# A change to a kernel

A Trainium2 kernel in raw Bass. Each change is traced through the code before it is run; then its result is given, and at the end why.

## The inputs

From the reference program:

~~~python
kernel_name = 'mk_xattn_ffn_d1_seqx_r8_8e9638'
~~~

The reference program's inputs, by name, type and shape:

~~~text
x: float32 [128, 64, 128]
ctx_1024: float32 [128, 64, 128]
L0_xattn_Wq: float32 [128, 128]
L0_xattn_Wk: float32 [128, 128]
L0_xattn_Wv: float32 [128, 128]
L0_ffn_router_w: float32 [128, 8]
L0_ffn_up_w: float32 [8, 128, 512]
L0_ffn_down_w: float32 [8, 512, 128]
~~~

## The kernel

This version passes the check below. Parts that the changes do not touch are left out, as marked.

~~~python
from contextlib import ExitStack
import concourse.bass as bass
from concourse import mybir
F32 = mybir.dt.float32
F32R = mybir.dt.float32r
ALU = mybir.AluOpType
ACT = mybir.ActivationFunctionType
AX = mybir.AxisListType
P = 128
HEADS = 16
TOPK = 4
EPS = 1e-5
E_BASE = 2.718281828459045
def build(nc, x, ctx_in, wq, wk, wv, router_w, up_w, down_w, out):
    NSEQ, SEQ, D = x.shape
    _, _, HID = up_w.shape
    E = router_w.shape[1]
    DH = D // HEADS
    NORM = float(DH) ** -0.5
    PAIR = 2 * SEQ
    TOK = 512
    PAIRS = TOK // PAIR
    G = NSEQ * SEQ // TOK
    S = 2
    J = HEADS // S
    PARTS = 4
    T = HEADS // 2
    CH = HID // P
    U = E * CH
    HALF = PAIRS * SEQ
    LAG = 3
    NORM1, TURN_C, V_OUT, TURN_X, K_OUT, Q_OUT, V_MOVE = 2, 2, 5, 5, 10, 13, 17
    SCORE_EVERY = 3
    EXP = SCORE_EVERY * PAIRS
    NORM2, ROUTE, W_TURN = 17, 21, 31
    OUT = 7
    NH = 4
    POOL_LOW = [slot for slot in range(1, U, 2) if not ROUTE <= slot < ROUTE + 8]
    DVE_LOW = [slot for slot in range(U) if slot not in POOL_LOW]
    assert PAIR == P and D == P and S * 2 * PARTS * DH == P and G % 2 == 0
    x_v = x.rearrange("(g r b) s d -> g (b s) r d", r=PAIRS, b=2)
    c_v = ctx_in.rearrange("(g r b) s d -> g (b s) r d", r=PAIRS, b=2)
    o_v = out.rearrange("(g r b) s d -> g (b s) r d", r=PAIRS, b=2)
    with ExitStack() as stack:
        def sb(name, shape, dt=F32):
            return stack.enter_context(nc.sbuf_tensor(name, shape, dt))
        def ps(name, shape):
            return stack.enter_context(nc.psum_tensor(name, shape, F32))
        def sem(name):
            return stack.enter_context(nc.semaphore(name))
# ... lines 51 to 59 left out
        ident = sb("ident", [P, P])
        pick = sb("pick", [P, E, P], F32R)
# ... lines 62 to 70 left out
        xn = sb("xn", [P, PAIRS, D])
        cT_hi = sb("cT_hi", [P, TOK], F32R)
# ... lines 73 to 88 left out
        x1 = sb("x1", [P, 2, PAIRS, D])
        x2_hi = sb("x2_hi", [P, 2, TOK], F32R)
        x2_lo = sb("x2_lo", [P, 2, TOK], F32R)
        wT = sb("wT", [P, 2, TOK], F32R)
        logit_max = sb("logit_max", [P, PAIRS])
        logits = sb("logits", [P, PAIRS, E])
        expert_p = sb("expert_p", [P, PAIRS, E])
# ... lines 96 to 101 left out
        w_norm = sb("w_norm", [P, PAIRS, E])
        w_round = sb("w_round", [P, PAIRS, E], F32R)
        w_split = sb("w_split", [P, PAIRS, 2, E])
        h_full = sb("h_full", [P, 2, TOK])
        w_raw = h_full[:].rearrange("p a m -> p (a m)")[:, 0:3 * D].rearrange("p (i d) -> p i d", i=3)
        h_hi = sb("h_hi", [P, NH, TOK], F32R)
        h_lo = sb("h_lo", [P, NH, TOK], F32R)
        wb = sb("wb", [P, TOK])
        prod = sb("prod", [P, 2, TOK])
        acc = sb("acc", [P, 2, TOK])
        o_sb = sb("o_sb", [P, PAIRS, D])
        p_s = ps("p_s", [P, 2, 512])
        p_t = ps("p_t", [P, 512])
        p_m = ps("p_m", [P, 512])
        p_u = ps("p_u", [P, 2, 512])
        p_y = ps("p_y", [P, 2, 512])
# ... lines 118 to 138 left out
        xn_ready = [sem(f"xn_ready_{k}") for k in (1, 2)]
        c_turned = sem("c_turned")
        x_turned = sem("x_turned")
        cT_hi_ready = sem("cT_hi_ready")
        cT_lo_ready = sem("cT_lo_ready")
        xT_hi_ready = sem("xT_hi_ready")
        xT_lo_ready = sem("xT_lo_ready")
# ... lines 146 to 172 left out
        weights_ready = sem("weights_ready")
        wT_turned = sem("wT_turned")
        round_done = sem("round_done")
        compared = sem("compared")
        wT_ready = sem("wT_ready")
        wb_made = sem("wb_made")
        wb_ready = sem("wb_ready")
        up_done = sem("up_done")
        h_full_ready = sem("h_full_ready")
        h_hi_ready = sem("h_hi_ready")
        h_hi_dve = sem("h_hi_dve")
# ... lines 184 to 187 left out
        acc_ready = sem("acc_ready")
        out_turned = sem("out_turned")
        out_ready = sem("out_ready")
        block = stack.enter_context(nc.Block())
        def f32(ap):
            return ap.bitcast(F32)
        def raw_weights():
            return probs[:].rearrange("p r h k -> p (r h k)")
        def by_group(eng, front, back, experts, drain):
            def step(g, odd, with_experts, with_back, with_front):
                for slot in range(U):
                    if with_experts:
                        experts(g, odd, slot)
                    if with_back:
                        back(g + 1, 1 - odd, slot, with_front)
                    if with_front:
                        front(g + 2, odd, slot)
# ... lines 205 to 213 left out
            drain(G)
        def low_done(eng, g, slot):
            if slot < 0:
                g, slot = g - 1, slot + U
            if slot in POOL_LOW:
                eng.wait_ge(h_lo_pool, len(POOL_LOW) * g + POOL_LOW.index(slot) + 1)
            else:
                eng.wait_ge(h_lo_ready, len(DVE_LOW) * g + DVE_LOW.index(slot) + 1)
        def begun(g, n=1):
            return not isinstance(g, int) or g >= n
        @block.sync
        def _(sp):
# ... lines 226 to 228 left out
            def spread(rows_of, placed):
                for s in range(S):
                    for b in range(2):
                        for part in range(PARTS):
                            row = 2 * PARTS * DH * s + PARTS * DH * b + DH * part
                            to, src = rows_of(s, b, part, slice(row, row + DH))
                            sp.dma_start(f32(to), f32(src[64 * s:64 * s + 64, b, :, :])).then_inc(placed, 16)
            def load_x_c(g, odd):
                if begun(g):
                    sp.wait_ge(c_turned, g)
                sp.dma_start(c_in[:], c_v[g]).then_inc(c_loaded, 16)
                if begun(g, 2):
                    sp.wait_ge(x1_ready, PAIRS * (g - 1))
                sp.dma_start(x_in[:, odd], x_v[g]).then_inc(x_loaded, 16)
# ... lines 243 to 271 left out
            def back(g, odd, slot, beside):
                pass
            def store(g):
                sp.wait_ge(out_ready, g + 1)
                sp.dma_start(o_v[g], o_sb[:]).then_inc(stored, 16)
            def experts(g, odd, slot):
                if slot == OUT + 1 and begun(g):
                    store(g - 1)
            def drain(g):
                store(g - 1)
                sp.wait_ge(stored, 16 * G)
            by_group(sp, front, back, experts, drain)
        @block.gpsimd
        def _(pool):
            sel = probs[:, 0, :, :].rearrange("p h k -> p (h k)").rearrange("p (e m) -> p e m", e=E)
            nc.gpsimd.memset(ident[:], 0.0).then_inc(pool_const, 1)
            nc.gpsimd.memset(earlier[:], 1.0).then_inc(pool_const, 1)
            nc.gpsimd.memset(sel, 0.0).then_inc(pool_const, 1)
            nc.gpsimd.memset(minus_half[:], -0.5)
            nc.gpsimd.memset(e_base[:], E_BASE).then_inc(pool_const, 1)
            pool.wait_ge(pool_const, 4)
            nc.gpsimd.affine_select(out=ident[:], in_=ident[:], compare_op=ALU.not_equal, fill=1.0, base=0,
                                    pattern=[[-1, P]], channel_multiplier=1).then_inc(pool_const, 1)
            nc.gpsimd.affine_select(out=earlier[:], in_=earlier[:], compare_op=ALU.is_gt, fill=0.0, base=0,
                                    pattern=[[1, E], [-1, E]], channel_multiplier=0).then_inc(pool_const, 1)
            nc.gpsimd.affine_select(out=sel, in_=sel, compare_op=ALU.not_equal, fill=1.0, base=0,
                                    pattern=[[-1, E], [0, P]], channel_multiplier=1).then_inc(pool_const, 1)
            pool.wait_ge(pool_const, 7)
            nc.gpsimd.affine_select(out=sel, in_=sel, compare_op=ALU.not_equal, fill=1.0, base=-E,
                                    pattern=[[-1, E], [0, P]], channel_multiplier=1).then_inc(pool_const, 1)
            def inv_root(g, k):
                pool.wait_ge(var_ready[k], g + 1)
                nc.gpsimd.tensor_tensor(rstd[:], var_eps[:], minus_half[:], ALU.pow).then_inc(rstd_ready[k], 1)
            def front(g, odd, slot):
                if slot == NORM1:
                    inv_root(g, 0)
            def back(g, odd, slot, beside):
                if slot == NORM2:
                    inv_root(g, 1)
                if ROUTE + 1 <= slot < ROUTE + 1 + 2 * PAIRS and (slot - ROUTE) % 2:
                    r = (slot - ROUTE) // 2
                    pool.wait_ge(logits_read, g + 1)
                    nc.gpsimd.tensor_tensor(expert_p[:, r, :], e_base[:], logits[:, r, :], ALU.pow).then_inc(powers, 1)
                if slot == ROUTE + 2:
                    pool.wait_ge(compared, g + 1)
                    nc.gpsimd.tensor_tensor(same[:], same[:], earlier[:].unsqueeze(1).broadcast_to([P, PAIRS, E, E]),
                                            ALU.mult).then_inc(ties_marked, 1)
                    pool.wait_ge(ties_marked, g + 1)
                    nc.gpsimd.tensor_tensor(above[:], above[:], same[:], ALU.add).then_inc(rank_in, 1)
            def add(g, odd, e):
                pool.wait_ge(prod_ready, E * g + e + 1)
                if e >= 2:
                    pool.wait_ge(acc_ready, (E - 1) * g + e - 1)
                nc.gpsimd.tensor_tensor(acc[:, odd, :], acc[:, odd, :], prod[:, e % 2, :], ALU.add).then_inc(acc_ready, 1)
            def experts(g, odd, slot):
                if slot in (0, CH) and begun(g):
                    add(g - 1, 1 - odd, E - 2 + slot // CH)
                if slot % CH == 0 and slot // CH >= 3:
                    add(g, odd, slot // CH - 2)
                if slot in POOL_LOW:
                    pool.wait_ge(h_hi_dve, U // 2 * g + slot // 2 + 1)
                    nc.gpsimd.tensor_tensor(h_lo[:, slot % NH, :], h_full[:, slot % 2, :], f32(h_hi[:, slot % NH, :]),
                                            ALU.subtract).then_inc(h_lo_pool, 1)
            def drain(g):
                add(g - 1, 1, E - 2)
                add(g - 1, 1, E - 1)
            by_group(pool, front, back, experts, drain)
        @block.scalar
        def _(act):
            def front(g, odd, slot):
                if slot == TURN_C:
                    act.wait_ge(c_turned, g + 1)
                    nc.scalar.copy(cT_hi[:], p_t[:]).then_inc(cT_hi_ready, 1)
                if slot == TURN_X:
                    act.wait_ge(x_turned, g + 1)
                    nc.scalar.copy(xT_hi[:], p_t[:]).then_inc(xT_hi_ready, 1)
                if slot == V_OUT:
                    if begun(g):
                        act.wait_ge(v_placed, 16 * 4 * g)
                    act.wait_ge(v_made, g + 1)
                    nc.scalar.activation(v_sb[:].rearrange("p r h c -> p (r h c)"), p_m[:], ACT.Relu).then_inc(v_ready, 1)
                if slot == K_OUT:
                    if begun(g):
                        act.wait_ge(k_placed, 16 * 2 * S * PARTS * g)
                    act.wait_ge(k_made, g + 1)
                    nc.scalar.activation(k_hi[:], p_t[:].rearrange("p (r b k) -> p b r k", b=2, k=SEQ),
                                         ACT.Relu).then_inc(k_hi_ready, 1)
                if slot == Q_OUT:
                    if begun(g):
                        act.wait_ge(q_placed, 16 * 2 * S * PARTS * g)
                    act.wait_ge(q_made, g + 1)
                    nc.scalar.activation(q_hi[:], p_t[:].rearrange("p (r b k) -> p b k r", b=2, k=SEQ),
                                         ACT.Relu).then_inc(q_hi_ready, 1)
            def back(g, odd, slot, beside):
                if slot == EXP:
                    for r in range(PAIRS):
                        act.wait_ge(shifted, PAIRS * g + r + 1)
                        nc.scalar.activation(probs[:, r, :, :], probs[:, r, :, :], ACT.Exp, scale=NORM).then_inc(exp_done, 1)
                if EXP + 2 <= slot < EXP + PAIRS:
                    r = slot - EXP
                    act.wait_ge(turned, PAIRS * g + r + 1)
                    act.wait_ge(av_done, PAIRS * g + r)
                    nc.scalar.copy(probsT[:].rearrange("p t m -> p (t m)"),
                                   p_s[:].rearrange("p s m -> p (s m)")).then_inc(pT_ready, 1)
                if slot == NORM2 + 2:
                    act.wait_ge(x2_turned, g + 1)
                    nc.scalar.copy(x2_hi[:, odd, :], p_t[:]).then_inc(x2_hi_ready, 1)
                if slot == W_TURN:
                    act.wait_ge(wT_turned, g + 1)
                    nc.scalar.copy(wT[0:2 * E, odd, :], p_m[0:2 * E, :]).then_inc(wT_ready, 1)
            def spread_weight(g, e):
                act.wait_ge(wb_made, E * g + e + 1)
                if e or begun(g):
                    act.wait_ge(prod_ready, E * g + e)
                nc.scalar.copy(wb[:], p_y[:, (e + 1) % 2, :]).then_inc(wb_ready, 1)
            def experts(g, odd, slot):
                if slot % CH == 1:
                    if slot > CH:
                        spread_weight(g, slot // CH - 1)
                    elif begun(g):
                        spread_weight(g - 1, E - 1)
                act.wait_ge(up_done, U * g + slot + 1)
                if slot >= 2 or begun(g):
                    low_done(act, g, slot - 2)
                nc.scalar.activation(h_full[:, slot % 2, :], p_u[:, slot % 2, :], ACT.Gelu_apprx_tanh).then_inc(h_full_ready, 1)
                if slot % 2 == 0:
                    if slot >= NH or begun(g):
                        act.wait_ge(down_done, U * g + slot - NH + 1)
                    nc.scalar.activation(h_hi[:, slot % NH, :], p_u[:, slot % 2, :], ACT.Gelu_apprx_tanh).then_inc(h_hi_ready, 1)
            def drain(g):
                spread_weight(g - 1, E - 1)
            by_group(act, front, back, experts, drain)
        @block.vector
        def _(dve):
            nc.vector.memset(f32(q_rows[:]), 0.0).then_inc(zeroed, 1)
            nc.vector.memset(v_rows[:], 0.0).then_inc(zeroed, 1)
            nc.vector.memset(f32(wT[:]), 0.0).then_inc(zeroed, 1)
            nc.vector.memset(f32(k_rows[:]), 0.0).then_inc(zeroed, 1)
            dve.wait_ge(zeroed, 4)
# ... lines 411 to 417 left out
            for i in range(3):
                w = p_m[:, i * D:(i + 1) * D]
                w = w.rearrange("p (t h d) -> p h d t", h=2, d=DH) if i == 1 else w.rearrange("p (j s d) -> p s d j", s=S, d=DH)
                to = lambda t: t[:, i, :].rearrange("p (a b c) -> p a b c", a=2, b=DH)
                nc.vector.tensor_copy(to(w_hi), w).then_inc(w_step, 1)
                dve.wait_ge(w_step, i + 1)
                nc.vector.tensor_tensor(to(w_lo), w, f32(to(w_hi)), ALU.subtract).then_inc(w_split_done, 1)
            nc.vector.tensor_copy(r_hi[:], r_raw[:]).then_inc(w_step, 1)
            dve.wait_ge(w_step, 4)
            nc.vector.tensor_tensor(r_lo[:], r_raw[:], f32(r_hi[:]), ALU.subtract).then_inc(w_split_done, 1)
            def split_weights():
                raw = raw_weights()
                for loaded, hi, lo, done in ((up_loaded, up_hi[:].rearrange("p e h -> p (e h)"), up_lo[:].rearrange("p e h -> p (e h)"), up_split),
                                             (dn_loaded, dn_hi[:].rearrange("p e c d -> p (e c d)"), dn_lo[:].rearrange("p e c d -> p (e c d)"), dn_split)):
                    dve.wait_ge(loaded, 16)
                    nc.vector.tensor_copy(hi, raw).then_inc(done, 1)
                    dve.wait_ge(done, 1)
                    nc.vector.tensor_tensor(lo, raw, f32(hi), ALU.subtract).then_inc(done, 1)
                dve.wait_ge(dn_split, 2)
            def moments(g, k, src):
                for r in range(PAIRS):
                    i = nc.vector.bn_stats(stats[:, r, :], src[:, r, :])
                i.then_inc(ln_step[k], 1)
                dve.wait_ge(ln_step[k], 2 * g + 1)
                nc.vector.memset(var_eps[:], 0.0)
                for r in range(PAIRS):
                    i = nc.vector.bn_aggr(mean_var[:, r, :], stats[:, r, :])
                i.then_inc(ln_step[k], 1)
                dve.wait_ge(ln_step[k], 2 * g + 2)
                nc.vector.tensor_scalar(var_eps[:], mean_var[:, :, 1], EPS, None, ALU.add).then_inc(var_ready[k], 1)
            def normalise(g, k, src):
                dve.wait_ge(rstd_ready[k], g + 1)
                for r in range(PAIRS):
                    i = nc.vector.tensor_scalar(xn[:, r, :], src[:, r, :], mean_var[:, r, 0:1], rstd[:, r:r + 1],
                                                ALU.subtract, ALU.mult)
                i.then_inc(xn_ready[k], 1)
            def front(g, odd, slot):
                if slot == NORM1:
                    dve.wait_ge(x_loaded, 16 * (g + 1))
                    moments(g, 0, x_in[:, odd])
                if slot == NORM1 + 1:
                    if begun(g, 2):
                        dve.wait_ge(x2_turned, g - 1)
                    normalise(g, 0, x_in[:, odd])
                if slot == TURN_C:
                    dve.wait_ge(cT_hi_ready, g + 1)
                    nc.vector.tensor_tensor(cT_lo[:], p_t[:], f32(cT_hi[:]), ALU.subtract).then_inc(cT_lo_ready, 1)
                if slot == TURN_X:
                    dve.wait_ge(xT_hi_ready, g + 1)
                    nc.vector.tensor_tensor(xT_lo[:], p_t[:], f32(xT_hi[:]), ALU.subtract).then_inc(xT_lo_ready, 1)
                if slot == K_OUT:
                    dve.wait_ge(k_hi_ready, g + 1)
# ... lines 470 to 482 left out
            def back(g, odd, slot, beside):
                if slot < EXP and slot % SCORE_EVERY < 2:
                    r = slot // SCORE_EVERY
                    sc = p_s[:].rearrange("p s (j k) -> p (s j) k", k=SEQ)
                    if slot % SCORE_EVERY == 0:
                        dve.wait_ge(scores_ready, PAIRS * g + r + 1)
                        nc.vector.tensor_reduce(row_max[:], sc, AX.X, ALU.max).then_inc(max_ready, 1)
                    else:
                        dve.wait_ge(max_ready, PAIRS * g + r + 1)
# ... lines 492 to 497 left out
                            dve.wait_ge(av_done, PAIRS * g + r)
                        nc.vector.tensor_copy(probsT[:].rearrange("p t m -> p (t m)"),
                                              p_s[:].rearrange("p s m -> p (s m)")).then_inc(pT_ready, 1)
                if slot == EXP or EXP + 1 < slot < EXP + 1 + PAIRS:
                    r = max(slot - EXP - 1, 0)
                    dve.wait_ge(av_done, PAIRS * g + r + 1)
                    o = p_m[:, 0:T * 4 * (DH + 1)].rearrange("p (t b h d) -> p b t h d", t=T, b=2, h=2)
                    inv = inv_sum[:].rearrange("p (t h) -> p t h", h=2)
                    for b in range(2):
# ... lines 507 to 516 left out
                    nc.vector.tensor_tensor(x1[:, odd, r, :], x_in[:, odd, r, :], att[:].rearrange("p h d -> p (h d)"),
                                            ALU.add).then_inc(x1_ready, 1)
                if slot == NORM2:
                    dve.wait_ge(x1_ready, PAIRS * (g + 1))
                    moments(g, 1, x1[:, odd])
                if slot == NORM2 + 1:
                    dve.wait_ge(x_turned, g + 1 + beside)
                    normalise(g, 1, x1[:, odd])
                if slot == NORM2 + 2:
                    dve.wait_ge(x2_hi_ready, g + 1)
                    nc.vector.tensor_tensor(x2_lo[:, odd, :], p_t[:], f32(x2_hi[:, odd, :]), ALU.subtract).then_inc(x2_lo_ready, 1)
                if slot == ROUTE + 1:
                    dve.wait_ge(logits_ready, g + 1)
                    lg = p_m[:, 0:PAIRS * E].rearrange("p (r e) -> p r e", e=E)
                    nc.vector.tensor_reduce(logit_max[:], lg, AX.X, ALU.max).then_inc(route_step, 1)
                    dve.wait_ge(route_step, 6 * g + 1)
                    nc.vector.tensor_tensor(logits[:], lg, logit_max[:].unsqueeze(2).broadcast_to([P, PAIRS, E]),
# ... lines 534 to 537 left out
                    own = logits[:].unsqueeze(3).broadcast_to([P, PAIRS, E, E])
                    nc.vector.tensor_tensor(above[:], other, own, ALU.is_gt)
                    nc.vector.tensor_tensor(same[:], other, own, ALU.is_equal).then_inc(compared, 1)
                if slot == ROUTE + 6:
                    dve.wait_ge(rank_in, g + 1)
                    nc.vector.tensor_reduce(rank[:], above[:], AX.X, ALU.add).then_inc(route_step, 1)
                if slot == ROUTE + 8:
                    dve.wait_ge(powers, PAIRS * (g + 1))
                    dve.wait_ge(route_step, 6 * g + 2)
                    nc.vector.scalar_tensor_tensor(out=w_sel[:].rearrange("p r e -> p (r e)"), in0=rank[:].rearrange("p r e -> p (r e)"),
                                                   scalar=TOPK - 0.5, in1=expert_p[:].rearrange("p r e -> p (r e)"),
                                                   op0=ALU.is_lt, op1=ALU.mult).then_inc(route_step, 1)
                    dve.wait_ge(route_step, 6 * g + 3)
                    nc.vector.tensor_reduce(w_sum[:], w_sel[:], AX.X, ALU.add).then_inc(route_step, 1)
                if slot == ROUTE + 9:
                    dve.wait_ge(route_step, 6 * g + 4)
                    nc.vector.reciprocal(w_inv[:], w_sum[:]).then_inc(route_step, 1)
                    dve.wait_ge(route_step, 6 * g + 5)
# ... lines 556 to 560 left out
                    nc.vector.tensor_copy(w_split[:, :, 0, :], f32(w_round[:]))
                    nc.vector.tensor_tensor(w_split[:, :, 1, :], w_norm[:], f32(w_round[:]), ALU.subtract).then_inc(weights_ready, 1)
            def weigh(g, odd, e):
                dve.wait_ge(down_done, U * g + CH * (e + 1))
                dve.wait_ge(wb_ready, E * g + e + 1)
                if e >= 3:
                    dve.wait_ge(acc_ready, (E - 1) * g + e - 2)
                elif e in (1, 2) and begun(g):
                    dve.wait_ge(acc_ready, (E - 1) * g)
                to = acc[:, odd, :] if e == 0 else prod[:, e % 2, :]
                nc.vector.tensor_tensor(to, p_y[:, e % 2, :], wb[:], ALU.mult).then_inc(prod_ready, 1)
            def residual(g, odd):
                dve.wait_ge(out_turned, g + 1)
                if begun(g):
                    dve.wait_ge(stored, 16 * g)
                nc.vector.tensor_tensor(o_sb[:].rearrange("p r d -> p (r d)"), p_t[:],
                                        x1[:, odd].rearrange("p r d -> p (r d)"), ALU.add).then_inc(out_ready, 1)
            def experts(g, odd, slot):
                first = not begun(g)
                if slot % CH == 3:
                    if slot > CH:
                        weigh(g, odd, slot // CH - 1)
                    elif not first:
                        weigh(g - 1, 1 - odd, E - 1)
                dve.wait_ge(h_full_ready, U * g + slot + 1)
                if slot % 2:
                    if slot >= NH or not first:
                        dve.wait_ge(down_done, U * g + slot - NH + 1)
                    nc.vector.tensor_copy(h_hi[:, slot % NH, :], h_full[:, slot % 2, :]).then_inc(h_hi_dve, 1)
                if slot in DVE_LOW:
                    if slot % 2:
                        dve.wait_ge(h_hi_dve, U // 2 * g + slot // 2 + 1)
                    else:
                        dve.wait_ge(h_hi_ready, U // 2 * g + slot // 2 + 1)
                    nc.vector.tensor_tensor(h_lo[:, slot % NH, :], h_full[:, slot % 2, :], f32(h_hi[:, slot % NH, :]),
                                            ALU.subtract).then_inc(h_lo_ready, 1)
                if slot == OUT and not first:
                    residual(g - 1, 1 - odd)
            def drain(g):
                weigh(g - 1, 1, E - 1)
                residual(g - 1, 1)
            by_group(dve, front, back, experts, drain)
        @block.tensor
        def _(pe):
            pe.wait_ge(w_loaded, 64)
            pe.wait_ge(pool_const, 5)
            for i in range(3):
                mm = nc.tensor.transpose(p_m[:, i * D:(i + 1) * D], w_raw[:, i, :], ident[:])
            mm.then_inc(w_turned, 1)
            pe.wait_ge(w_split_done, 4)
            def three(out, lhs_hi, lhs_lo, rhs_hi, rhs_lo, start=True, stop=True):
                nc.tensor.matmul(out, lhs_hi, rhs_hi, start=start, stop=False)
                nc.tensor.matmul(out, lhs_hi, rhs_lo, start=False, stop=False)
                return nc.tensor.matmul(out, lhs_lo, rhs_hi, start=False, stop=stop)
            def turn(bank, src):
                for r in range(4):
                    mm = nc.tensor.transpose(bank[:, r * P:(r + 1) * P], src[:, r, :], ident[:])
                return mm
            def front(g, odd, slot):
                if slot == TURN_C:
                    pe.wait_ge(c_loaded, 16 * (g + 1))
                    if begun(g, 2):
                        pe.wait_ge(x2_hi_ready, g - 1)
                        pe.wait_ge(x2_lo_ready, g - 1)
                    turn(p_t, c_in).then_inc(c_turned, 1)
                if slot == TURN_X:
                    pe.wait_ge(cT_hi_ready, g + 1)
                    pe.wait_ge(cT_lo_ready, g + 1)
                    pe.wait_ge(xn_ready[0], g + 1)
                    turn(p_t, xn).then_inc(x_turned, 1)
                if slot == V_OUT:
                    if begun(g, 2):
                        pe.wait_ge(wT_ready, g - 1)
                    for r in range(PAIRS):
                        tok = slice(r * P, (r + 1) * P)
                        mm = three(p_m[:, tok], cT_hi[:, tok], cT_lo[:, tok], w_hi[:, 1, :], w_lo[:, 1, :])
                    mm.then_inc(v_made, 1)
                if slot == K_OUT:
                    pe.wait_ge(xT_hi_ready, g + 1)
                    pe.wait_ge(xT_lo_ready, g + 1)
                    if begun(g, 3):
                        pe.wait_ge(out_ready, g - 2)
                    three(p_t[:], w_hi[:, 0, :], w_lo[:, 0, :], cT_hi[:], cT_lo[:]).then_inc(k_made, 1)
                if slot == Q_OUT:
                    pe.wait_ge(k_hi_ready, g + 1)
                    pe.wait_ge(k_lo_ready, g + 1)
                    three(p_t[:], w_hi[:, 2, :], w_lo[:, 2, :], xT_hi[:], xT_lo[:]).then_inc(q_made, 1)
            def back(g, odd, slot, beside):
                if slot < EXP and slot % SCORE_EVERY == 0:
                    r = slot // SCORE_EVERY
                    if r == 0:
                        if begun(g):
                            pe.wait_ge(pT_ready, PAIRS * g)
                        pe.wait_ge(k_placed, 16 * 2 * S * PARTS * (g + 1))
                        pe.wait_ge(q_placed, 16 * 2 * S * PARTS * (g + 1))
                    else:
                        pe.wait_ge(shifted, PAIRS * g + r)
                    for j in range(J):
                        mm = nc.tensor.matmul(p_s[:, j // 4, j % 4 * S * SEQ:(j % 4 + 1) * S * SEQ], q_rows[:, j, :, r],
                                              k_rows[:, j, :, r, :], start=True, stop=True)
                    mm.then_inc(scores_ready, 1)
                if EXP + 1 <= slot < EXP + 1 + PAIRS:
                    r = slot - EXP - 1
                    pe.wait_ge(pT_ready, PAIRS * g + r + 1)
                    if r == 0:
                        pe.wait_ge(v_placed, 16 * 4 * (g + 1))
                        if beside:
                            pe.wait_ge(v_ready, g + 2)
                    else:
                        pe.wait_ge(o_read, PAIRS * g + r)
                    vr = v_rows[:, r, :, :, :].rearrange("p b h (d t) -> p (b h) d t", t=T)
                    w = 4 * (DH + 1)
                    for t in range(T):
                        mm = nc.tensor.matmul(p_m[:, t * w:(t + 1) * w], probsT[:, t, :], vr[:, :, :, t], start=True, stop=True)
                    mm.then_inc(av_done, 1)
                if EXP <= slot < EXP + PAIRS:
                    r = slot - EXP
                    if r == 0:
                        pe.wait_ge(shifted, PAIRS * (g + 1))
                    pe.wait_ge(exp_done, PAIRS * g + r + 1)
                    for t in range(T):
                        mm = nc.tensor.transpose(p_s[:, t // 4, t % 4 * P:(t % 4 + 1) * P],
                                                 probs[:, r, 2 * t:2 * t + 2, :].rearrange("p h k -> p (h k)"), ident[:])
                    mm.then_inc(turned, 1)
                if slot == NORM2 + 2:
                    pe.wait_ge(xn_ready[1], g + 1)
                    if beside:
                        pe.wait_ge(q_hi_ready, g + 2)
                        pe.wait_ge(q_lo_ready, g + 2)
                    turn(p_t, xn).then_inc(x2_turned, 1)
                if slot == ROUTE:
                    pe.wait_ge(x2_hi_ready, g + 1)
                    pe.wait_ge(x2_lo_ready, g + 1)
                    pe.wait_ge(o_read, PAIRS * (g + 1))
                    for r in range(PAIRS):
                        tok = slice(r * P, (r + 1) * P)
                        mm = three(p_m[:, r * E:(r + 1) * E], x2_hi[:, odd, tok], x2_lo[:, odd, tok], r_hi[:], r_lo[:])
                    mm.then_inc(logits_ready, 1)
                if slot == W_TURN:
                    pe.wait_ge(weights_ready, g + 1)
                    for r in range(PAIRS):
                        mm = nc.tensor.transpose(p_m[0:2 * E, r * P:(r + 1) * P],
                                                 w_split[:, r, :, :].rearrange("p a e -> p (a e)"), ident[:])
                    mm.then_inc(wT_turned, 1)
            def down(g, unit):
                e, c = unit // CH, unit % CH
                if unit % 2:
                    pe.wait_ge(h_hi_dve, U // 2 * g + unit // 2 + 1)
                else:
                    pe.wait_ge(h_hi_ready, U // 2 * g + unit // 2 + 1)
                low_done(pe, g, unit)
                if c == 0 and (e or begun(g)):
                    pe.wait_ge(wb_ready, E * g + e)
                three(p_y[:, e % 2, :], dn_hi[:, e, c, :], dn_lo[:, e, c, :], h_hi[:, unit % NH, :], h_lo[:, unit % NH, :],
                      start=(c == 0), stop=(c == CH - 1)).then_inc(down_done, 1)
            def turn_out(g, odd):
                pe.wait_ge(acc_ready, (E - 1) * (g + 1))
                turn(p_t, acc[:, odd, :].rearrange("p (r m) -> p r m", r=PAIRS)).then_inc(out_turned, 1)
            def spread_weight(g, odd, e):
                if e == 0:
                    pe.wait_ge(wT_ready, g + 1)
                if e or begun(g):
                    pe.wait_ge(prod_ready, E * g + e)
                nc.tensor.matmul(p_y[:, (e + 1) % 2, :], pick[:, e, :], wT[:, odd, :], start=True, stop=True).then_inc(wb_made, 1)
            def experts(g, odd, slot):
                first = not begun(g)
                e, c = slot // CH, slot % CH
                if slot == 0:
                    pe.wait_ge(x2_lo_ready, g + 1)
                    pe.wait_ge(x2_hi_ready, g + 1)
                    if first:
                        pe.wait_ge(dn_split, 2)
                if slot >= 2 or not first:
                    if slot % 2:
                        pe.wait_ge(h_full_ready, U * g + slot - 1)
                    else:
                        pe.wait_ge(h_hi_ready, U // 2 * g + slot // 2)
                hid = slice(c * P, (c + 1) * P)
                three(p_u[:, slot % 2, :], up_hi[:, e, hid], up_lo[:, e, hid], x2_hi[:, odd, :], x2_lo[:, odd, :]).then_inc(up_done, 1)
                if slot >= LAG:
                    down(g, slot - LAG)
                elif not first:
                    down(g - 1, U + slot - LAG)
                if c == 0:
                    if e:
                        spread_weight(g, odd, e - 1)
                    elif not first:
                        spread_weight(g - 1, 1 - odd, E - 1)
                if slot == OUT - 1 and not first:
                    if not isinstance(g, int) or g < G - 2:
                        pe.wait_ge(xT_hi_ready, g + 3)
                        pe.wait_ge(xT_lo_ready, g + 3)
                    turn_out(g - 1, 1 - odd)
            def drain(g):
                down(g - 1, U - LAG)
                spread_weight(g - 1, 1, E - 1)
                for unit in range(U - LAG + 1, U):
                    down(g - 1, unit)
                turn_out(g - 1, 1)
            by_group(pe, front, back, experts, drain)
_INS = ['x', 'ctx_1024', 'L0_xattn_Wq', 'L0_xattn_Wk', 'L0_xattn_Wv', 'L0_ffn_router_w', 'L0_ffn_up_w', 'L0_ffn_down_w']
_OUTS = [((128, 64, 128), 'float32')]
def kernel(**inputs):
# ... lines 764 to 769 left out
    for name in _INS:
        a = _np.ascontiguousarray(inputs[name])
        arrays[f"in_{name}_dram"] = a
        args.append(nc.dram_tensor(f"in_{name}_dram", a.shape, _mybir.dt.from_np(a.dtype), kind="ExternalInput").ap())
    for i, (shape, dtype) in enumerate(_OUTS):
        dt = _mybir.dt.from_np(_np.dtype(dtype))
        args.append(nc.dram_tensor(f"out_{i}_dram", shape, dt, kind="ExternalOutput").ap())
# ... lines 777 to 780 left out
~~~

## The check

Each version is built for the chip and then run in the instruction-level simulator with its race detector on. The run must end, and the outputs must be finite and agree with the reference within bounds. A version can fail by a data race, a semaphore race, a deadlock, NaN or inf, wrong values, a read of memory that it has not written, or a refusal by the build. The simulator fills memory that was never written with NaN and refuses most reads of bytes that still belong to an earlier tile.

## Change 1, to the kernel above

~~~diff
--- before.py
+++ after.py
@@ -29,13 +29,14 @@
     U = E * CH
     HALF = PAIRS * SEQ
     LAG = 3
-    NORM1, TURN_C, V_OUT, TURN_X, K_OUT, Q_OUT, V_MOVE = 2, 2, 5, 5, 10, 13, 17
+    TURN_C, NORM1, V_OUT, TURN_X, K_OUT, Q_OUT, V_MOVE = 1, 2, 3, 8, 10, 14, 18
     SCORE_EVERY = 3
     EXP = SCORE_EVERY * PAIRS
-    NORM2, ROUTE, W_TURN = 17, 21, 31
-    OUT = 7
+    NORM2, TURN_X2, ROUTE = 18, 21, 23
+    POWERS = (25, 26, 27, 29)
+    W_TURN, OUT = 2, 6
     NH = 4
-    POOL_LOW = [slot for slot in range(1, U, 2) if not ROUTE <= slot < ROUTE + 8]
+    POOL_LOW = [slot for slot in range(1, U, 2) if slot not in POWERS] + [6, 10]
     DVE_LOW = [slot for slot in range(U) if slot not in POOL_LOW]
     assert PAIR == P and D == P and S * 2 * PARTS * DH == P and G % 2 == 0
     x_v = x.rearrange("(g r b) s d -> g (b s) r d", r=PAIRS, b=2)
@@ -89,7 +90,7 @@
         x1 = sb("x1", [P, 2, PAIRS, D])
         x2_hi = sb("x2_hi", [P, 2, TOK], F32R)
         x2_lo = sb("x2_lo", [P, 2, TOK], F32R)
-        wT = sb("wT", [P, 2, TOK], F32R)
+        wT = sb("wT", [P, TOK], F32R)
         logit_max = sb("logit_max", [P, PAIRS])
         logits = sb("logits", [P, PAIRS, E])
         expert_p = sb("expert_p", [P, PAIRS, E])
@@ -102,13 +103,13 @@
         w_norm = sb("w_norm", [P, PAIRS, E])
         w_round = sb("w_round", [P, PAIRS, E], F32R)
         w_split = sb("w_split", [P, PAIRS, 2, E])
-        h_full = sb("h_full", [P, 2, TOK])
+        h_full = sb("h_full", [P, NH, TOK])
         w_raw = h_full[:].rearrange("p a m -> p (a m)")[:, 0:3 * D].rearrange("p (i d) -> p i d", i=3)
         h_hi = sb("h_hi", [P, NH, TOK], F32R)
         h_lo = sb("h_lo", [P, NH, TOK], F32R)
         wb = sb("wb", [P, TOK])
         prod = sb("prod", [P, 2, TOK])
-        acc = sb("acc", [P, 2, TOK])
+        acc = sb("acc", [P, TOK])
         o_sb = sb("o_sb", [P, PAIRS, D])
         p_s = ps("p_s", [P, 2, 512])
         p_t = ps("p_t", [P, 512])
@@ -308,11 +309,11 @@
             def back(g, odd, slot, beside):
                 if slot == NORM2:
                     inv_root(g, 1)
-                if ROUTE + 1 <= slot < ROUTE + 1 + 2 * PAIRS and (slot - ROUTE) % 2:
-                    r = (slot - ROUTE) // 2
+                if slot in POWERS:
+                    r = POWERS.index(slot)
                     pool.wait_ge(logits_read, g + 1)
                     nc.gpsimd.tensor_tensor(expert_p[:, r, :], e_base[:], logits[:, r, :], ALU.pow).then_inc(powers, 1)
-                if slot == ROUTE + 2:
+                if slot == ROUTE + 3:
                     pool.wait_ge(compared, g + 1)
                     nc.gpsimd.tensor_tensor(same[:], same[:], earlier[:].unsqueeze(1).broadcast_to([P, PAIRS, E, E]),
                                             ALU.mult).then_inc(ties_marked, 1)
@@ -322,7 +323,7 @@
                 pool.wait_ge(prod_ready, E * g + e + 1)
                 if e >= 2:
                     pool.wait_ge(acc_ready, (E - 1) * g + e - 1)
-                nc.gpsimd.tensor_tensor(acc[:, odd, :], acc[:, odd, :], prod[:, e % 2, :], ALU.add).then_inc(acc_ready, 1)
+                nc.gpsimd.tensor_tensor(acc[:], acc[:], prod[:, e % 2, :], ALU.add).then_inc(acc_ready, 1)
             def experts(g, odd, slot):
                 if slot in (0, CH) and begun(g):
                     add(g - 1, 1 - odd, E - 2 + slot // CH)
@@ -330,7 +331,7 @@
                     add(g, odd, slot // CH - 2)
                 if slot in POOL_LOW:
                     pool.wait_ge(h_hi_dve, U // 2 * g + slot // 2 + 1)
-                    nc.gpsimd.tensor_tensor(h_lo[:, slot % NH, :], h_full[:, slot % 2, :], f32(h_hi[:, slot % NH, :]),
+                    nc.gpsimd.tensor_tensor(h_lo[:, slot % NH, :], h_full[:, slot % NH, :], f32(h_hi[:, slot % NH, :]),
                                             ALU.subtract).then_inc(h_lo_pool, 1)
             def drain(g):
                 add(g - 1, 1, E - 2)
@@ -367,18 +368,15 @@
                     for r in range(PAIRS):
                         act.wait_ge(shifted, PAIRS * g + r + 1)
                         nc.scalar.activation(probs[:, r, :, :], probs[:, r, :, :], ACT.Exp, scale=NORM).then_inc(exp_done, 1)
-                if EXP + 2 <= slot < EXP + PAIRS:
-                    r = slot - EXP
+                if EXP + 3 <= slot < EXP + 1 + PAIRS:
+                    r = slot - EXP - 1
                     act.wait_ge(turned, PAIRS * g + r + 1)
                     act.wait_ge(av_done, PAIRS * g + r)
                     nc.scalar.copy(probsT[:].rearrange("p t m -> p (t m)"),
                                    p_s[:].rearrange("p s m -> p (s m)")).then_inc(pT_ready, 1)
-                if slot == NORM2 + 2:
+                if slot == TURN_X2:
                     act.wait_ge(x2_turned, g + 1)
                     nc.scalar.copy(x2_hi[:, odd, :], p_t[:]).then_inc(x2_hi_ready, 1)
-                if slot == W_TURN:
-                    act.wait_ge(wT_turned, g + 1)
-                    nc.scalar.copy(wT[0:2 * E, odd, :], p_m[0:2 * E, :]).then_inc(wT_ready, 1)
             def spread_weight(g, e):
                 act.wait_ge(wb_made, E * g + e + 1)
                 if e or begun(g):
@@ -390,10 +388,13 @@
                         spread_weight(g, slot // CH - 1)
                     elif begun(g):
                         spread_weight(g - 1, E - 1)
+                if slot == W_TURN + 1:
+                    act.wait_ge(wT_turned, g + 1)
+                    nc.scalar.copy(wT[0:2 * E, :], p_m[0:2 * E, :]).then_inc(wT_ready, 1)
                 act.wait_ge(up_done, U * g + slot + 1)
-                if slot >= 2 or begun(g):
-                    low_done(act, g, slot - 2)
-                nc.scalar.activation(h_full[:, slot % 2, :], p_u[:, slot % 2, :], ACT.Gelu_apprx_tanh).then_inc(h_full_ready, 1)
+                if slot >= NH or begun(g):
+                    low_done(act, g, slot - NH)
+                nc.scalar.activation(h_full[:, slot % NH, :], p_u[:, slot % 2, :], ACT.Gelu_apprx_tanh).then_inc(h_full_ready, 1)
                 if slot % 2 == 0:
                     if slot >= NH or begun(g):
                         act.wait_ge(down_done, U * g + slot - NH + 1)
@@ -455,7 +456,7 @@
                 if slot == NORM1:
                     dve.wait_ge(x_loaded, 16 * (g + 1))
                     moments(g, 0, x_in[:, odd])
-                if slot == NORM1 + 1:
+                if slot == NORM1 + 3:
                     if begun(g, 2):
                         dve.wait_ge(x2_turned, g - 1)
                     normalise(g, 0, x_in[:, odd])
@@ -498,8 +499,8 @@
                             dve.wait_ge(av_done, PAIRS * g + r)
                         nc.vector.tensor_copy(probsT[:].rearrange("p t m -> p (t m)"),
                                               p_s[:].rearrange("p s m -> p (s m)")).then_inc(pT_ready, 1)
-                if slot == EXP or EXP + 1 < slot < EXP + 1 + PAIRS:
-                    r = max(slot - EXP - 1, 0)
+                if slot == EXP or EXP + 2 < slot < EXP + 2 + PAIRS:
+                    r = max(slot - EXP - 2, 0)
                     dve.wait_ge(av_done, PAIRS * g + r + 1)
                     o = p_m[:, 0:T * 4 * (DH + 1)].rearrange("p (t b h d) -> p b t h d", t=T, b=2, h=2)
                     inv = inv_sum[:].rearrange("p (t h) -> p t h", h=2)
@@ -522,7 +523,7 @@
                 if slot == NORM2 + 1:
                     dve.wait_ge(x_turned, g + 1 + beside)
                     normalise(g, 1, x1[:, odd])
-                if slot == NORM2 + 2:
+                if slot == TURN_X2:
                     dve.wait_ge(x2_hi_ready, g + 1)
                     nc.vector.tensor_tensor(x2_lo[:, odd, :], p_t[:], f32(x2_hi[:, odd, :]), ALU.subtract).then_inc(x2_lo_ready, 1)
                 if slot == ROUTE + 1:
@@ -538,10 +539,10 @@
                     own = logits[:].unsqueeze(3).broadcast_to([P, PAIRS, E, E])
                     nc.vector.tensor_tensor(above[:], other, own, ALU.is_gt)
                     nc.vector.tensor_tensor(same[:], other, own, ALU.is_equal).then_inc(compared, 1)
-                if slot == ROUTE + 6:
+                if slot == ROUTE + 5:
                     dve.wait_ge(rank_in, g + 1)
                     nc.vector.tensor_reduce(rank[:], above[:], AX.X, ALU.add).then_inc(route_step, 1)
-                if slot == ROUTE + 8:
+                if slot == ROUTE + 7:
                     dve.wait_ge(powers, PAIRS * (g + 1))
                     dve.wait_ge(route_step, 6 * g + 2)
                     nc.vector.scalar_tensor_tensor(out=w_sel[:].rearrange("p r e -> p (r e)"), in0=rank[:].rearrange("p r e -> p (r e)"),
@@ -549,7 +550,7 @@
                                                    op0=ALU.is_lt, op1=ALU.mult).then_inc(route_step, 1)
                     dve.wait_ge(route_step, 6 * g + 3)
                     nc.vector.tensor_reduce(w_sum[:], w_sel[:], AX.X, ALU.add).then_inc(route_step, 1)
-                if slot == ROUTE + 9:
+                if slot == ROUTE + 8:
                     dve.wait_ge(route_step, 6 * g + 4)
                     nc.vector.reciprocal(w_inv[:], w_sum[:]).then_inc(route_step, 1)
                     dve.wait_ge(route_step, 6 * g + 5)
@@ -567,7 +568,7 @@
                     dve.wait_ge(acc_ready, (E - 1) * g + e - 2)
                 elif e in (1, 2) and begun(g):
                     dve.wait_ge(acc_ready, (E - 1) * g)
-                to = acc[:, odd, :] if e == 0 else prod[:, e % 2, :]
+                to = acc[:] if e == 0 else prod[:, e % 2, :]
                 nc.vector.tensor_tensor(to, p_y[:, e % 2, :], wb[:], ALU.mult).then_inc(prod_ready, 1)
             def residual(g, odd):
                 dve.wait_ge(out_turned, g + 1)
@@ -586,13 +587,13 @@
                 if slot % 2:
                     if slot >= NH or not first:
                         dve.wait_ge(down_done, U * g + slot - NH + 1)
-                    nc.vector.tensor_copy(h_hi[:, slot % NH, :], h_full[:, slot % 2, :]).then_inc(h_hi_dve, 1)
+                    nc.vector.tensor_copy(h_hi[:, slot % NH, :], h_full[:, slot % NH, :]).then_inc(h_hi_dve, 1)
                 if slot in DVE_LOW:
                     if slot % 2:
                         dve.wait_ge(h_hi_dve, U // 2 * g + slot // 2 + 1)
                     else:
                         dve.wait_ge(h_hi_ready, U // 2 * g + slot // 2 + 1)
-                    nc.vector.tensor_tensor(h_lo[:, slot % NH, :], h_full[:, slot % 2, :], f32(h_hi[:, slot % NH, :]),
+                    nc.vector.tensor_tensor(h_lo[:, slot % NH, :], h_full[:, slot % NH, :], f32(h_hi[:, slot % NH, :]),
                                             ALU.subtract).then_inc(h_lo_ready, 1)
                 if slot == OUT and not first:
                     residual(g - 1, 1 - odd)
@@ -627,6 +628,8 @@
                     pe.wait_ge(cT_hi_ready, g + 1)
                     pe.wait_ge(cT_lo_ready, g + 1)
                     pe.wait_ge(xn_ready[0], g + 1)
+                    if begun(g, 3):
+                        pe.wait_ge(out_ready, g - 2)
                     turn(p_t, xn).then_inc(x_turned, 1)
                 if slot == V_OUT:
                     if begun(g, 2):
@@ -638,8 +641,6 @@
                 if slot == K_OUT:
                     pe.wait_ge(xT_hi_ready, g + 1)
                     pe.wait_ge(xT_lo_ready, g + 1)
-                    if begun(g, 3):
-                        pe.wait_ge(out_ready, g - 2)
                     three(p_t[:], w_hi[:, 0, :], w_lo[:, 0, :], cT_hi[:], cT_lo[:]).then_inc(k_made, 1)
                 if slot == Q_OUT:
                     pe.wait_ge(k_hi_ready, g + 1)
@@ -659,8 +660,8 @@
                         mm = nc.tensor.matmul(p_s[:, j // 4, j % 4 * S * SEQ:(j % 4 + 1) * S * SEQ], q_rows[:, j, :, r],
                                               k_rows[:, j, :, r, :], start=True, stop=True)
                     mm.then_inc(scores_ready, 1)
-                if EXP + 1 <= slot < EXP + 1 + PAIRS:
-                    r = slot - EXP - 1
+                if EXP + 2 <= slot < EXP + 2 + PAIRS:
+                    r = slot - EXP - 2
                     pe.wait_ge(pT_ready, PAIRS * g + r + 1)
                     if r == 0:
                         pe.wait_ge(v_placed, 16 * 4 * (g + 1))
@@ -673,8 +674,8 @@
                     for t in range(T):
                         mm = nc.tensor.matmul(p_m[:, t * w:(t + 1) * w], probsT[:, t, :], vr[:, :, :, t], start=True, stop=True)
                     mm.then_inc(av_done, 1)
-                if EXP <= slot < EXP + PAIRS:
-                    r = slot - EXP
+                if EXP + 1 <= slot < EXP + 1 + PAIRS:
+                    r = slot - EXP - 1
                     if r == 0:
                         pe.wait_ge(shifted, PAIRS * (g + 1))
                     pe.wait_ge(exp_done, PAIRS * g + r + 1)
@@ -682,7 +683,7 @@
                         mm = nc.tensor.transpose(p_s[:, t // 4, t % 4 * P:(t % 4 + 1) * P],
                                                  probs[:, r, 2 * t:2 * t + 2, :].rearrange("p h k -> p (h k)"), ident[:])
                     mm.then_inc(turned, 1)
-                if slot == NORM2 + 2:
+                if slot == TURN_X2:
                     pe.wait_ge(xn_ready[1], g + 1)
                     if beside:
                         pe.wait_ge(q_hi_ready, g + 2)
@@ -696,12 +697,6 @@
                         tok = slice(r * P, (r + 1) * P)
                         mm = three(p_m[:, r * E:(r + 1) * E], x2_hi[:, odd, tok], x2_lo[:, odd, tok], r_hi[:], r_lo[:])
                     mm.then_inc(logits_ready, 1)
-                if slot == W_TURN:
-                    pe.wait_ge(weights_ready, g + 1)
-                    for r in range(PAIRS):
-                        mm = nc.tensor.transpose(p_m[0:2 * E, r * P:(r + 1) * P],
-                                                 w_split[:, r, :, :].rearrange("p a e -> p (a e)"), ident[:])
-                    mm.then_inc(wT_turned, 1)
             def down(g, unit):
                 e, c = unit // CH, unit % CH
                 if unit % 2:
@@ -715,13 +710,13 @@
                       start=(c == 0), stop=(c == CH - 1)).then_inc(down_done, 1)
             def turn_out(g, odd):
                 pe.wait_ge(acc_ready, (E - 1) * (g + 1))
-                turn(p_t, acc[:, odd, :].rearrange("p (r m) -> p r m", r=PAIRS)).then_inc(out_turned, 1)
+                turn(p_t, acc[:].rearrange("p (r m) -> p r m", r=PAIRS)).then_inc(out_turned, 1)
             def spread_weight(g, odd, e):
                 if e == 0:
                     pe.wait_ge(wT_ready, g + 1)
                 if e or begun(g):
                     pe.wait_ge(prod_ready, E * g + e)
-                nc.tensor.matmul(p_y[:, (e + 1) % 2, :], pick[:, e, :], wT[:, odd, :], start=True, stop=True).then_inc(wb_made, 1)
+                nc.tensor.matmul(p_y[:, (e + 1) % 2, :], pick[:, e, :], wT[:], start=True, stop=True).then_inc(wb_made, 1)
             def experts(g, odd, slot):
                 first = not begun(g)
                 e, c = slot // CH, slot % CH
@@ -746,10 +741,16 @@
                         spread_weight(g, odd, e - 1)
                     elif not first:
                         spread_weight(g - 1, 1 - odd, E - 1)
-                if slot == OUT - 1 and not first:
+                if slot == W_TURN:
+                    pe.wait_ge(weights_ready, g + 1)
+                    for r in range(PAIRS):
+                        mm = nc.tensor.transpose(p_m[0:2 * E, r * P:(r + 1) * P],
+                                                 w_split[:, r, :, :].rearrange("p a e -> p (a e)"), ident[:])
+                    mm.then_inc(wT_turned, 1)
+                if slot == OUT and not first:
                     if not isinstance(g, int) or g < G - 2:
-                        pe.wait_ge(xT_hi_ready, g + 3)
-                        pe.wait_ge(xT_lo_ready, g + 3)
+                        pe.wait_ge(cT_hi_ready, g + 3)
+                        pe.wait_ge(cT_lo_ready, g + 3)
                     turn_out(g - 1, 1 - odd)
             def drain(g):
                 down(g - 1, U - LAG)
~~~

### Trace

1. The diff in order.
   - Constants: `TURN_C` 2→1, `V_OUT` 5→3, `TURN_X` 5→8, `Q_OUT` 14, `V_MOVE` 18, `NORM2` 18, new `TURN_X2` 21, `ROUTE` 23, `POWERS`, `W_TURN` 2, `OUT` 6. `POOL_LOW` gains `[6, 10]`.
   - Buffers: `wT` and `acc` lose their factor of 2; `h_full` grows from 2 to `NH` = 4 slices.
   - Pool: powers at `POWERS`; tie marking at `ROUTE + 3`; `acc[:]`; `h_full[:, slot % NH, :]`.
   - ACT: probsT copies at slots 15 and 16; x2_hi at `TURN_X2`; the wT copy moves into `experts` at slot 3; `low_done` reaches back `NH`.
   - - DVE: normalise at `NORM1 + 3`; attention output one slot later for r = 1 to 3 (r = 0 stays at `EXP`); routing steps at +5, +7, +8; new h_full index.
   - PE: the `out_ready` wait moves from `K_OUT` to `TURN_X`; turns and AV one slot later; `W_TURN` moves into `experts`; `turn_out` at slot 6 waits on cT instead of xT.

2. Space. One 512-column fp32 slice is 2 KiB per partition. `h_full` adds 4 KiB, `wT` and `acc` give back 2 KiB each, so the net is zero. `w_raw` takes the first 384 columns of the flattened `h_full` and still fits. `f32(wT[:])` in the memset remains a legal view of a 2-D tensor.

3. Front constants on PE. `TURN_C` at slot 1 runs `turn(p_t, c_in).then_inc(c_turned, 1)`. ACT then waits `c_turned` and writes `cT_hi`, incrementing `cT_hi_ready`. DVE waits on that and writes `cT_lo`, incrementing `cT_lo_ready`. Who orders PE's first read of these two? The read is in `V_OUT`: `three(p_m[:, tok], cT_hi[:, tok], cT_lo[:, tok], w_hi[:, 1, :], w_lo[:, 1, :])`. Its only wait is `pe.wait_ge(wT_ready, g - 1)` under `begun(g, 2)`.

4. Before the change both `TURN_X` and `V_OUT` were 5. PE's `front` tests `TURN_X` first, with `pe.wait_ge(cT_hi_ready, g + 1)` and `pe.wait_ge(cT_lo_ready, g + 1)`, so those waits stood ahead of `V_OUT` on the same queue. Now `TURN_X` = 8 and `V_OUT` = 3, and the waits come five slots after the read.

5. Run by hand for group 0. Setup leaves PE past `w_split_done` ≥ 4. Front slot 1: wait `c_loaded` ≥ 16, four transposes into p_t, `c_turned` = 1. Front slot 2 holds no PE work. Front slot 3: `begun(0, 2)` is false, so no wait; twelve matmuls follow at once, reading `cT_hi` and `cT_lo`. ACT may only start its copy once `c_turned` reaches 1, and DVE starts after that copy. Could another wait cover it? Earlier PE waits concern weights, constants and `c_in`, none of which follows the cT writes. The left-out part of `by_group` could place other work between slots, but no printed `back` or `experts` line in slots 1 to 3 can know of group 0's cT before that group has been fronted. Engines run independently unless a semaphore joins them, as the Trainium skill's architecture page states. Nothing orders ACT's and DVE's writes against PE's read. On group 0 the bytes are also unwritten when first read.

6. Steady trip, g + 2 = 2: `V_OUT` waits `wT_ready` ≥ 1. ACT makes that copy in `experts` slot 3, after its own `front` slot 1, so `cT_hi` is then covered by queue order. `cT_lo` comes from DVE, and `wT_ready` does not cover it: `weights_ready` was raised in the preceding pass. The race persists there for `cT_lo`.

7. `POOL_LOW`. `probs` holds 4·16·64 = 4096 values and serves as raw weights, so E·HID = 4096 and U = 32. The odd slots without 25, 27 and 29 give 13 entries, and `[6, 10]` makes 15, with index(6) = 13. Pool executes in slot order: 1, 3, 5, 6, 7, 9, 10, 11, 13, 15, 17, 19, 21, 23, 31. `low_done` for slot 6 in group 0 waits `h_lo_pool` ≥ 14, which is the completion of slot 23. PE meets it in `down(0, 6)`, issued at slot 9. Slot 23 on Pool needs `h_hi_dve` ≥ 12, hence DVE slot 23, ACT slot 23 and PE's up matmul for slot 23, all behind the blocked wait. That is a cycle: a certain hang at slot 9 of the first expert pass. The same index order would also let slot 7's wait (≥ 4) pass on slot 6's increment, but the hang comes before PE reaches `down(0, 7)`.

8. Pool slot 6 waits `h_hi_dve` ≥ 4, which is DVE's slot 7 copy, although `h_hi` of slot 6 is ACT's. DVE slot 7 waits `h_full_ready` ≥ 8, raised by ACT after its slot 6 `h_hi` on a strict FIFO queue. The order follows by that chain, and no second fault is needed here.

9. `wT` with one copy: PE's `spread_weight(g - 1, ..., E - 1)` reads it at slot 0, before the transposes at slot 2. ACT overwrites it only after `wT_turned`, and PE matmuls complete in program order. Closed. p_m: `V_OUT` of g + 2 at slot 3 waits `wT_ready` ≥ g + 1, so ACT has read the turned weights. Closed.

10. p_t: `turn_out` at slot 6 waits for both cT readers; `TURN_X` at slot 8 waits for `out_ready`. For g + 2 = 3 it needs 1, which is `residual(0)` at slot 6 of group 1. Closed. For `acc`, the next group's e = 0 write is at slot 7, after `residual` at slot 6 waited `out_turned` on the same DVE queue. Closed.

11. Weighing. Two faults stand. The missing cT waits act in the very first front, at slot 3, long before expert slot 9. That fault is an unordered write and read on every schedule, and the race detector sees it before NaN from unwritten bytes could reach an output. The `POOL_LOW` order would hang the run later. The forecast is a data race on `cT_hi`/`cT_lo` between PE's V matmuls and the ACT and DVE writes.

Verdict before the run: it fails with a data race (chance of passing: 2 in 100).

### Result

The version read memory that it had not written, or went out of bounds.

~~~text
RuntimeError: Attempt to read data for sbuf tensor cT_hi (id: 27) accessed memory that's uninitialized
~~~

## Trying a fix

Step 5 found this: the uninitialized `cT_hi` is PE's group 0 read at `V_OUT` = 3, ahead of the waits at `TURN_X` = 8. The repair waits at the read for both halves. Step 7's `POOL_LOW` order, hidden behind it, is sorted too.

~~~diff
--- before.py
+++ after.py
@@ -37,5 +37,5 @@
     W_TURN, OUT = 2, 6
     NH = 4
-    POOL_LOW = [slot for slot in range(1, U, 2) if slot not in POWERS] + [6, 10]
+    POOL_LOW = sorted([slot for slot in range(1, U, 2) if slot not in POWERS] + [6, 10])
     DVE_LOW = [slot for slot in range(U) if slot not in POOL_LOW]
     assert PAIR == P and D == P and S * 2 * PARTS * DH == P and G % 2 == 0
@@ -633,4 +633,6 @@
                     turn(p_t, xn).then_inc(x_turned, 1)
                 if slot == V_OUT:
+                    pe.wait_ge(cT_hi_ready, g + 1)
+                    pe.wait_ge(cT_lo_ready, g + 1)
                     if begun(g, 2):
                         pe.wait_ge(wT_ready, g - 1)
~~~

PE's slot 3 now follows the ACT and DVE copies of slot 1, which need nothing from PE beyond slot 1, so no cycle arises. Sorted, the 15 entries of `POOL_LOW` match Pool's issue order, and slot 6 waits for count 4. Pool's slots 6 and 10 wait on DVE's slots 7 and 11, before PE's slots 9 and 13. The main risk is a left-out line, such as DVE's first `probsT` copies, that depends on a moved slot. Chance of passing: 85 in 100.

The patched version passed the check.

The run confirms that the two hunks together pass the check; neither was tested alone, and the patched version was not run on a chip. The patch cures both faults and keeps every slot of the change. Its cT waits at `TURN_X` and before `turn_out` are now redundant. Pool's slots 6 and 10 still wait on DVE's next odd copy, where `h_hi_ready` would be the direct wait.

## Why change 1 failed

The rule that decides comes from the code: a read on one engine must be ordered after a compute write on another, by a wait on the semaphore that the producer's instruction raises or by a chain of waits and queue order that starts at that increment, or at one on a later compute instruction or drain of the producer's engine. Before the change `TURN_X` and `V_OUT` were both 5 and PE tests `TURN_X` first, so its two waits also protected `V_OUT`.

A chip would be harmed too (not run). The Trainium skill's architecture overview says engines run in parallel and meet only through semaphores, so the V product could use stale bytes.

The trace in hindsight. Steps 3 to 5 reached the cause. Step 11 went wrong in naming how it shows: "the race detector sees it before NaN from unwritten bytes could reach an output". It assumed without checking that the race report comes first, and treated unwritten bytes only as later NaN.

Step 5 already held "On group 0 the bytes are also unwritten when first read", and the check lists such a read as its own failure. The printed `front` gives PE no work between the transposes and the matmuls (the calls that start `by_group` are left out), while ACT needs a semaphore and a whole copy, so the refusal of an unwritten read was the likelier form.

Step 7's hang is a sound count, but no run showed it: the earlier fault stopped the failing version, and the patched version sorts the list, so that the index of a slot is again its place in Pool's issue order.

To carry over. When slot constants are reordered, check for each moved reader whether the waits that ordered it stood in another branch that used to run ahead of it, at the same slot or an earlier one. If on the first trip a plain matmul, as here, reads SBUF bytes with no earlier writer at all, and it is likely to run before the writer, expect the uninitialised-read refusal rather than a race report.
